# A change to a kernel

A Trainium2 kernel in Tile. Each change is traced through the code before it is run; then its result is given, and at the end why.

## The inputs

From the reference program:

~~~python
kernel_name = 'mk_seq_preln_d2_jaxref_r4_bf4af1'
~~~

The reference program's inputs, by name, type and shape:

~~~text
L0_attn_x: float32 [8, 512, 256]
L0_attn_W_in: float32 [256, 1024]
L0_attn_conv_k: float32 [4, 256, 512]
L0_attn_conv_b: float32 [512]
L0_attn_W_x: float32 [512, 96]
L0_attn_W_dt: float32 [64, 512]
L0_attn_b_dt: float32 [512]
L0_attn_A_log: float32 [512, 16]
L0_attn_D: float32 [512]
L0_attn_W_out: float32 [512, 256]
L0_ffn_ln1_w: float32 [256]
L0_ffn_ln1_b: float32 [256]
L0_ffn_ln2_w: float32 [256]
L0_ffn_ln2_b: float32 [256]
L0_ffn_conv_w: float32 [256, 1, 3]
L0_ffn_attn_w: float32 [256, 768]
L0_ffn_proj_w: float32 [256, 256]
L0_ffn_router_w: float32 [256, 4]
L0_ffn_expert_wv: float32 [4, 256, 2048]
L0_ffn_expert_proj: float32 [4, 1024, 256]
L1_attn_W_in: float32 [256, 1024]
L1_attn_conv_w: float32 [512, 1, 4]
L1_attn_ln_gamma: float32 [512]
L1_attn_ln_beta: float32 [512]
L1_attn_W_xproj: float32 [512, 33]
L1_attn_A_param: float32 [512, 16]
L1_attn_D: float32 [512]
L1_attn_W_out: float32 [512, 256]
L1_ffn_Wg: float32 [16, 256]
L1_ffn_bias_corr: float32 [16]
L1_ffn_W1: float32 [16, 128, 256]
L1_ffn_W2: float32 [16, 256, 128]
L1_ffn_Ws1: float32 [256, 256]
L1_ffn_Ws2: float32 [256, 256]
~~~

## The kernel

This version passes the check below. Parts that the changes do not touch are left out, as marked.

~~~python
from contextlib import ExitStack
import numpy as np
import concourse.bass as bass
import concourse.tile as tile
from concourse import mybir
from concourse._compat import with_exitstack
F32 = mybir.dt.float32
F32R = mybir.dt.float32r
BF16 = mybir.dt.bfloat16
I32 = mybir.dt.int32
U32 = mybir.dt.uint32
AF = mybir.ActivationFunctionType
ALU = mybir.AluOpType
AX = mybir.AxisListType
PSUM = bass.MemoryType.PSUM
DRAM = bass.MemoryType.DRAM
P = 128
B, T, C = 8, 512, 256
NT = T // P
NC = B * NT
DI = 512
NS = 16
NH, HD = 16, 16
E1, F1 = 4, 1024
E2, F2, K2 = 16, 128, 4
NB1 = NC + E1 - 1
EPS = 1e-5
NEG = -1e30
C_ID, C_SEL, C_COS, C_SIN, C_IOTA, C_PART, C_END = np.cumsum([0, 128, 128, NT * 8, NT * 16, 128, 1]).tolist()
C_TRI, C_MQK, C_MKQ, C_ALL = np.cumsum([C_END, 128, 128, 128]).tolist()
def shape_constants():
    c = np.zeros((P, C_ALL), np.float32)
    i = np.arange(P)
    c[:, C_ID:C_SEL] = np.eye(P)
    c[:, C_TRI:C_MQK] = i[:, None] < i[None, :]
    c[:, C_MQK:C_MKQ] = np.where(i[None, :] > i[:, None], NEG, 0.0)
    c[:, C_MKQ:C_ALL] = np.where(i[None, :] < i[:, None], NEG, 0.0)
    for q in range(4):
        c[i, C_SEL + 32 * q + 8 * q + i // NS] = 1.0
    inv = (1.0 / 10000.0 ** (np.arange(0, HD, 2, dtype=np.float32) / HD)).astype(np.float32)
    f = np.arange(T, dtype=np.float32)[:, None] * inv
    f = f.reshape(NT, P, 8).transpose(1, 0, 2)
    c[:, C_COS:C_SIN] = np.cos(f).reshape(P, -1)
    sin = np.sin(f)
    c[:, C_SIN:C_IOTA] = np.stack([-sin, sin], 2).reshape(P, -1)
    c[:, C_IOTA:C_PART] = np.arange(128)
    c[:, C_PART] = i
    return c
@with_exitstack
def body(ctx: ExitStack, tc: tile.TileContext, g: dict):
    nc = tc.nc
    PE, ACT, DVE, POOL, SP = nc.tensor, nc.scalar, nc.vector, nc.gpsimd, nc.sync
    n_ = [0]
    def nm(s):
        n_[0] += 1
        return f"{s}_{n_[0]}"
    class Pool:
        def __init__(self, stack, name, space=None, **tags):
            k = {} if space is None else {"space": space}
            self.pool = stack.enter_context(tc.tile_pool(name=name, bufs=1, **k))
            self.tags = tags
        def __call__(self, tag, n=None, dt=F32, p=P):
            size, bufs = self.tags[tag]
            t = self.pool.tile([P, size], dt, tag=tag, bufs=bufs, name=nm(tag))
            return t[0:p, 0 : n or size]
    def small(pool, shape, dt=F32, tag=None, bufs=2):
        tag = tag or "sm" + "_".join(map(str, shape)) + str(dt).split(".")[-1]
        return pool.tile(shape, dt, tag=tag, bufs=bufs, name=nm("sm"))
    kp = ctx.enter_context(tc.tile_pool(name="const", bufs=1))
    dp = ctx.enter_context(tc.tile_pool(name="scratch", bufs=1, space=DRAM))
    def sm(*a, **k):
        return small(sp, *a, **k)
    def scratch(name, shape):
        return dp.tile(shape, F32, name=name)
    def split(hi, lo, src):
        ACT.copy(hi, src)
        DVE.tensor_tensor(lo, src, hi.bitcast(F32), ALU.subtract)
    con = kp.tile([P, C_END], F32, name="con")
    SP.dma_start(con, g["consts"][:, 0:C_END])
# ... lines 80 to 85 left out
    c16 = kp.tile([P, 512], BF16, name="c16")
    tri16, mqk16, mkq16, ident16 = (c16[:, 128 * i : 128 * (i + 1)] for i in range(4))
    mhalf = kp.tile([P, NT], F32, name="mhalf")
    POOL.memset(mhalf, -0.5)
    lg = kp.tile([P, NC, E1], F32, name="lg")
    si1 = kp.tile([P, NC], I32, name="si1")
    def load(pool, name, shape, src):
        t = pool.tile(shape, F32, name=name)
        SP.dma_start(t, src)
        return t
    def by_rows(src):
        return src.rearrange("(k p) m -> p k m", p=P)
    xz_d = scratch("xz_d", [B * T, C])
    n_d = scratch("n_d", [B * T, C])
    back = scratch("back", [NB1 * P, C])
    def rows(dram, b):
        return dram[b * T : (b + 1) * T, :].rearrange("(c p) x -> p c x", p=P)
    def as3(t, n=NT):
        return t.rearrange("p (c x) -> p c x", c=n)
    def rstd_of(mv, n, tag):
        ve = sm([P, n], tag=tag + "ve")
        rs = sm([P, n], tag=tag + "rs")
        POOL.tensor_scalar(ve, mv[:, :, 1], EPS, 1.0, ALU.add, ALU.mult)
        POOL.tensor_tensor(rs, ve, mhalf[:, :n], ALU.pow)
        return rs
    def layernorm(dst, src, tag):
        s3, d3 = as3(src), as3(dst)
        st = sm([P, NT, 6], tag=tag + "st")
        mv = sm([P, NT, 2], tag=tag + "mv")
        for c in range(NT):
            DVE.bn_stats(st[:, c, :], s3[:, c, :])
        for c in range(NT):
            DVE.bn_aggr(mv[:, c, :], st[:, c, :])
        rs = rstd_of(mv, NT, tag)
        for c in range(NT):
            DVE.tensor_scalar(d3[:, c, :], s3[:, c, :], mv[:, c, 0:1], rs[:, c : c + 1], ALU.subtract, ALU.mult)
        return dst
    def transposed(pt, src3, k):
        for c in range(NT):
            PE.transpose(pt[:, c * P : (c + 1) * P], src3[:, c, k * P : (k + 1) * P], ident)
        return pt
    def halves_T(pool, tag, ptag, src, pad):
        hs = [pool(tag, dt=F32R).rearrange("p (k t) -> p k t", k=2) for _ in range(2)]
        if pad:
            for h in hs:
                POOL.memset(h[:, :, 0:pad].bitcast(F32), 0.0)
        for k in range(2):
            pt = transposed(ps(ptag), as3(src), k)
            split(*(h[:, k, pad : pad + 512] for h in hs), pt)
        return hs
    def mm3(out, pairs, start=True, stop=True):
        seq = [x for (lh, ll), (rh, rl) in pairs for x in ((lh, rh), (lh, rl), (ll, rh))]
        for i, (a, b_) in enumerate(seq):
            PE.matmul(out, a, b_, start=start and i == 0, stop=stop and i == len(seq) - 1)
    def silu2(dst, src, th):
        ACT.activation(th, src, AF.Tanh)
        DVE.scalar_tensor_tensor(dst, th, 1.0, src, ALU.add, ALU.mult)
    def project_out(dst, res, yT, w, nk, ptag):
        for c2 in range(2):
            po = ps(ptag)
            for cc in range(2):
                c = 2 * c2 + cc
                for k in range(nk):
                    PE.matmul(
                        po[:, cc * C : (cc + 1) * C],
                        yT[k][:, c * P : (c + 1) * P],
                        w[:, k, :],
                        start=k == 0,
                        stop=k == nk - 1,
                    )
            s = slice(c2 * 512, (c2 + 1) * 512)
            DVE.tensor_tensor(dst[:, s], po, res[:, s], ALU.add)
    def phase1(st):
        A = Pool(
            st,
            "p1",
            w=(1024, 3),
            x=(1024, 1),
            xT=(2 * 516, 2),
            u=(512, 8),
            D=(512, 5),
            du=(512, 5),
            acc=(2048, 1),
            c2=(512, 3),
            bc=(512, 1),
            dA=(512, 3),
            h=(512, 8),
            Bb=(512, 2),
            sr=(512, 2),
            x1=(1024, 2),
            z=(1024, 1),
            mn=(1024, 1),
            hT=(516, 2),
            hc=(512, 1),
            mh=(1024, 2),
            qk=(2048, 1),
            V=(1104, 1),
            st=(2048, 1),
            qkT=(1024, 2),
            rot=(512, 2),
            ex=(512, 5),
        )
        w1 = A.pool
        wx = load(w1, "wx", [P, 4, 96], by_rows(g["L0_attn_W_x"]))
        wdt = w1.tile([97, DI], F32, name="wdt")
        POOL.memset(wdt[0:32, :], 0.0)
        SP.dma_start(wdt[32:96, :], g["L0_attn_W_dt"])
        SP.dma_start(wdt[96:97, :], g["L0_attn_b_dt"])
        wo0 = load(w1, "wo0", [P, 4, C], by_rows(g["L0_attn_W_out"]))
        A0 = load(w1, "A0", [P, 4, NS], by_rows(g["L0_attn_A_log"]))
        ACT.activation(A0, A0, AF.Exp)
        DVE.tensor_scalar(A0, A0, -1.0, None, ALU.mult)
        D0 = load(w1, "D0", [P, 4], g["L0_attn_D"])
        ln1w, ln1b, ln2w, ln2b = (load(w1, n, [P, 2], g[f"L0_ffn_{n}"]) for n in ("ln1_w", "ln1_b", "ln2_w", "ln2_b"))
        cw3 = load(w1, "cw3", [P, 2, 3], g["L0_ffn_conv_w"])
        wproj = load(w1, "wproj", [P, 2, C], by_rows(g["L0_ffn_proj_w"]))
        wrt = load(w1, "wrt", [P, 2, E1], by_rows(g["L0_ffn_router_w"]))
        cbias = w1.tile([33, DI], F32R, name="cbias")
        ones_r = w1.tile([33, 2], F32R, name="ones_r")
        wqkv = w1.tile([P, 2, 2, 768], F32R, name="wqkv")
        wconv = scratch("wconv", [8, P, 1024])
        wres = scratch("wres", [2, P, 1024])
        srd = [scratch(f"srd_{i}", [P, NT, 512]) for i in range(2)]
        bcd = [scratch(f"bcd_{i}", [NS, 512]) for i in range(2)]
        def prepare():
            t = A("c2", 384)
            SP.dma_start(t, g["consts"][:, C_END:C_ALL])
            DVE.tensor_copy(c16[:, 0:384], t)
            DVE.tensor_copy(ident16, ident)
            brow = A("c2", p=1)
            SP.dma_start(brow, g["L0_attn_conv_b"])
            DVE.tensor_scalar(brow, brow, 0.5, None, ALU.mult)
            zero = A("c2", p=33)
            POOL.memset(zero, 0.0)
            DVE.tensor_copy(cbias, zero)
            ACT.copy(cbias[0:1, :], brow)
            DVE.tensor_tensor(brow, brow, cbias[0:1, :].bitcast(F32), ALU.subtract)
            ACT.copy(cbias[32:33, :], brow)
            DVE.tensor_scalar(ones_r, zero[:, 0:2], 1.0, None, ALU.add)
            wiT = as3(A("acc"))[:, :, 0:C]
            SP.dma_start(wiT, by_rows(g["W_inT"]))
            for oc in range(4):
                gi = oc // 2
                for kk in range(2):
                    kt = A("h").rearrange("p (k c m) -> p k c m", k=2, c=2)
                    for k in range(2):
                        SP.dma_start(
                            kt[:, k],
                            g["L0_attn_conv_k"][2 * kk + k, :, oc * P : (oc + 1) * P].rearrange("(c p) m -> p c m", p=P),
                        )
                    wh = A("w", dt=F32R)
                    for k in range(2):
                        pw = ps("a")
                        for m in range(2):
                            for c in range(2):
                                PE.matmul(
                                    pw[:, m * P : (m + 1) * P],
                                    wiT[:, gi * 2 + c, m * P : (m + 1) * P],
                                    kt[:, k, c],
                                    start=c == 0,
                                    stop=c == 1,
                                )
                        wf = A("c2", 256)
                        ACT.mul(wf, pw[:, 0:256], 0.5)
                        split(wh[:, k * 256 : (k + 1) * 256], wh[:, 512 + k * 256 : 512 + (k + 1) * 256], wf)
                    SP.dma_start(wconv[2 * oc + kk], wh.bitcast(F32))
            for k in range(2):
                wh = A("w", dt=F32R)
                w = A("c2")
                SP.dma_start(w, g["L0_attn_W_in"][k * P : (k + 1) * P, 512:1024])
                DVE.tensor_scalar(w, w, 0.5, None, ALU.mult)
                split(wh[:, 0:512], wh[:, 512:1024], w)
                SP.dma_start(wres[k], wh.bitcast(F32))
            for k in range(2):
                w = A("mh", 768)
                SP.dma_start(w, g["L0_ffn_attn_w"][k * P : (k + 1) * P, :])
                split(wqkv[:, 0, k], wqkv[:, 1, k], w)
        def L0_attn(b):
            xt = A("x")
            SP.dma_start(as3(xt), g["L0_attn_x"][b].rearrange("(c p) x -> p c x", p=P))
            layernorm(xt, xt, "la")
            xh, xl = halves_T(A, "xT", "a", xt, 3)
            u = [A("u") for _ in range(4)]
            for oc in range(4):
                ws = []
                for kk in range(2):
                    wf = A("w", dt=F32R)
                    SP.dma_start(wf.bitcast(F32), wconv[2 * oc + kk])
                    ws.append(wf.rearrange("p (s k c m) -> p s k c m", s=2, k=2, c=2))
                pc = ps("a")
                PE.matmul(
# ... lines 277 to 295 left out
            POOL.memset(dbc[96:97, :], 1.0)
            ACT.copy(dbc[0:96, :], pd[0:96, :])
            Bd = bcd[b % 2]
            SP.dma_start(Bd, dbc[0:16, :])
            Ct = sm([P, NT, NS], tag="Ct")
            pt = ps("a")
            for c in range(NT):
                PE.transpose(pt[:, c * 32 : (c + 1) * 32], dbc[0:32, c * P : (c + 1) * P], ident[0:32, 0:32])
            DVE.tensor_copy(Ct, pt[:, 0:128].rearrange("p (c n) -> p c n", c=NT)[:, :, 16:32])
            delta, du = [], []
            for k in range(4):
                pe = ps("a")
                PE.matmul(pe, wdt[:, k * P : (k + 1) * P], dbc, start=True, stop=True)
                d = A("D")
                ACT.activation(d, pe, AF.Exp)
                POOL.tensor_scalar(d, d, 1.0, 0.0, ALU.min, ALU.max)
                ACT.activation(d, d, AF.Ln, bias=1.0)
                POOL.tensor_scalar(d, d, 0.1, 1e-3, ALU.min, ALU.max)
                du_ = A("du")
                POOL.tensor_tensor(du_, d, u[k], ALU.mult)
                delta.append(d)
                du.append(du_)
            ws = []
            for k in range(2):
                wf = A("w", dt=F32R)
                SP.dma_start(wf.bitcast(F32), wres[k])
                ws.append(wf)
            for o in range(4):
                pr = ps("a")
                os_ = slice(o * P, (o + 1) * P)
                lo_ = slice(512 + o * P, 512 + (o + 1) * P)
                mm3(pr, [((ws[k][:, os_], ws[k][:, lo_]), (xh[:, k, 3:515], xl[:, k, 3:515])) for k in range(2)])
                sr = A("c2")
                silu2(sr, pr, sr)
                SP.dma_start(srd[b % 2][:, o, :], sr)
            acc = A("acc").rearrange("p (c d) -> p c d", c=NT)
            for n in range(NS):
                Bb = A("Bb")
                SP.dma_start(Bb, Bd[n : n + 1, :].to_broadcast([P, 512]))
                hs = []
                for k in range(4):
                    dA = A("dA")
                    ACT.activation(dA, delta[k], AF.Exp, scale=A0[:, k, n : n + 1])
                    h = A("h")
                    POOL.tensor_tensor(h, Bb, du[k], ALU.mult)
                    DVE.tensor_tensor_scan(h, dA, h, 0.0, ALU.mult, ALU.add)
                    hs.append(h)
                for c in range(NT):
                    pt = ps("s")
                    for k in range(4):
                        PE.transpose(pt[:, k * P : (k + 1) * P], hs[k][:, c * P : (c + 1) * P], ident)
                    Cn = Ct[:, c, n : n + 1]
                    if n == 0:
                        ACT.mul(acc[:, c, :], pt, Cn)
                    else:
                        DVE.scalar_tensor_tensor(acc[:, c, :], pt, Cn, acc[:, c, :], ALU.mult, ALU.add)
            for k in range(4):
                sr = A("sr")
                SP.dma_start(sr, srd[b % 2][:, k, :])
                pt = transposed(ps("s"), acc, k)
                DVE.scalar_tensor_tensor(u[k], u[k], D0[:, k : k + 1], pt, ALU.mult, ALU.add)
                POOL.tensor_tensor(u[k], u[k], sr, ALU.mult)
            x1 = A("x1")
            SP.dma_start(as3(x1), g["L0_attn_x"][b].rearrange("(c p) x -> p c x", p=P))
            project_out(x1, x1, u, wo0, 4, "s")
            return x1
        def L0_mha(b, x1):
            z = layernorm(A("z"), x1, "lm")
            h = layernorm(A("mn"), z, "lm")
            hp = [A("mh", dt=F32R).rearrange("p (k t) -> p k t", k=2) for _ in range(2)]
            for k in range(2):
                hT = A("hT")
                POOL.memset(hT[:, 0:2], 0.0)
                pt = transposed(ps("m"), as3(h), k)
                ACT.activation(hT[:, 2:514], pt, AF.Identity, bias=ln1b[:, k : k + 1], scale=ln1w[:, k : k + 1])
                hc = A("hc")
                POOL.tensor_scalar(hc, hT[:, 0:512], cw3[:, k, 0:1], 1.0, ALU.mult, ALU.mult)
                for j in (1, 2):
                    DVE.scalar_tensor_tensor(hc, hT[:, j : j + 512], cw3[:, k, j : j + 1], hc, ALU.mult, ALU.add)
                split(hp[0][:, k, :], hp[1][:, k, :], hc)
            qk = A("qk").rearrange("p (c m) -> p c m", c=NT)
            Vf = A("V")
            V = Vf[:, 0 : NT * NH * 17].rearrange("p (c h d) -> p c h d", c=NT, h=NH)
            POOL.memset(Vf, 1.0)
            for c in range(NT):
                cs = slice(c * P, (c + 1) * P)
                hh = [(hp[0][:, k, cs], hp[1][:, k, cs]) for k in range(2)]
                pq = ps("m")
                mm3(pq, [(hh[k], (wqkv[:, 0, k, 0:512], wqkv[:, 1, k, 0:512])) for k in range(2)])
                pv = ps("m", 256)
                mm3(pv, [(hh[k], (wqkv[:, 0, k, 512:768], wqkv[:, 1, k, 512:768])) for k in range(2)])
                ACT.copy(V[:, c, :, 0:HD], pv.rearrange("p (h d) -> p h d", h=NH))
                p4 = pq.rearrange("p (h s f) -> p h s f", h=2 * NH, s=2)
                rot = A("rot")
                r4 = rot.rearrange("p (h s f) -> p h s f", h=2 * NH, s=2)
                for s in range(2):
                    DVE.tensor_tensor(
                        r4[:, :, s, :],
                        p4[:, :, 1 - s, :],
                        sinT[:, c, s, :].unsqueeze(1).to_broadcast([P, 2 * NH, 8]),
                        ALU.mult,
                    )
                q3 = pq.rearrange("p (h f) -> p h f", f=8)
                qo = qk[:, c, :].rearrange("p (h f) -> p h f", f=8)
                DVE.tensor_tensor(qo, q3, cosT[:, c, :].unsqueeze(1).to_broadcast([P, 4 * NH, 8]), ALU.mult)
                POOL.tensor_tensor(qk[:, c, :], qk[:, c, :], rot, ALU.add)
            On = as3(A("mh"))
            for hg in range(4):
                attend(qk, Vf, On, hg)
            oT = A("mh").rearrange("p (k t) -> p k t", k=2)
            for k in range(2):
                ACT.copy(oT[:, k, :], transposed(ps("m"), On, k))
            z1 = z
            project_out(z1, z, [oT[:, k, :] for k in range(2)], wproj, 2, "m")
            POOL.tensor_tensor(x1, x1, z1, ALU.add)
            SP.dma_start(rows(xz_d, b), as3(x1))
            n = layernorm(A("mn"), z1, "lm")
            SP.dma_start(rows(n_d, b), as3(n))
            hs = []
            for k in range(2):
                hT = A("hT", 512)
                pt = transposed(ps("m"), as3(n), k)
                ACT.activation(hT, pt, AF.Identity, bias=ln2b[:, k : k + 1], scale=ln2w[:, k : k + 1])
                hs.append(hT)
            pl = ps("m", NT * E1)
            for c in range(NT):
                for k in range(2):
                    PE.matmul(
                        pl[:, c * E1 : (c + 1) * E1], hs[k][:, c * P : (c + 1) * P], wrt[:, k, :], start=k == 0, stop=k == 1
                    )
            DVE.tensor_copy(lg[:, b * NT : (b + 1) * NT, :].rearrange("p c e -> p (c e)"), pl)
            return z1
        def attend(qk, V, On, hg):
            st = A("st", dt=F32R).rearrange("p (c h m) -> p c h m", c=NT, h=8)
            sf = st.bitcast(F32)
            POOL.memset(sf[:, :, :, 48:64], 0.0)
            POOL.memset(sf[:, :, 4:8, 48:49], -1.0)
            qT = A("qkT", dt=F32R).rearrange("p (r t) -> p r t", r=2)
            kT = A("qkT", dt=F32R).rearrange("p (r t) -> p r t", r=2)
            for i, (hi2, lo) in enumerate(((32, 16), (16, 32))):
                src = qk[:, :, i * 256 + hg * 64 : i * 256 + hg * 64 + 64].rearrange("p c (h d) -> p c h d", h=4)
                hs = slice(4 * i, 4 * i + 4)
                ACT.copy(st[:, :, hs, 0:16], src)
                ACT.copy(st[:, :, hs, hi2 : hi2 + 16], src)
                POOL.tensor_tensor(st[:, :, hs, lo : lo + 16], src, sf[:, :, hs, 0:16], ALU.subtract)
            for i, dst in enumerate((qT, kT)):
                for r in range(2):
                    pt = ps("m")
                    h = 4 * i + 2 * r
                    for c in range(NT):
                        PE.transpose(
                            pt[:, c * P : (c + 1) * P],
                            sf[:, c, h : h + 2, :].rearrange("p h m -> p (h m)"),
                            ident,
                        )
                    ACT.copy(dst[:, r, :], pt)
            at = lambda i: (64 * (i // 2), i % 2)
            mx = sm([P, NT, 4], tag="mx")
            for c in range(NT):
                n = (c + 1) * P
                per = min(2, 512 // n)
                for h0 in range(0, 4, per):
                    pS = ps("m")
                    for i in range(per):
                        r0, r = at(h0 + i)
                        o = pS[:, i * n : (i + 1) * n]
                        PE.matmul(
                            o, qT[r0 : r0 + 48, r, c * P : n], kT[r0 : r0 + 48, r, 0:n], start=True, stop=False
                        )
                        PE.matmul(o[:, n - P : n], ident16, mqk16, start=False, stop=True)
                    DVE.tensor_reduce(
                        mx[:, c, h0 : h0 + per],
                        pS[:, 0 : per * n].rearrange("p (h n) -> p h n", h=per),
                        AX.X,
                        ALU.max,
                    )
            pm = ps("m", p=4)
            for c in range(NT):
                PE.transpose(pm[:, c * P : (c + 1) * P], mx[:, c, :], ident)
            mT = A("rot", dt=F32R, p=4)
            DVE.tensor_copy(mT, pm)
            for i in range(4):
                r0, r = at(i)
                SP.dma_start(qT[r0 + 48 : r0 + 49, r, :].bitcast(F32), mT[i : i + 1, :].bitcast(F32))
            po = ps("o")
            for c in range(NT):
                n = T - c * P
                per = min(2, 512 // n)
                pT = []
                for h0 in range(0, 4, per):
                    pS = ps("m")
                    for i in range(per):
                        r0, r = at(h0 + i)
                        o = pS[:, i * n : (i + 1) * n]
                        PE.matmul(
                            o,
                            kT[r0 : r0 + 49, r, c * P : (c + 1) * P],
                            qT[r0 : r0 + 49, r, c * P : T],
                            start=True,
                            stop=False,
                        )
                        PE.matmul(o[:, 0:P], ident16, mkq16, start=False, stop=True)
                    ex = A("ex")
                    ACT.activation(ex[:, 0 : per * n], pS[:, 0 : per * n], AF.Exp, scale=0.25)
                    for i in range(per):
                        j = 2 * ((h0 + i) % 2) + (h0 + i) // 2
                        pT.append((j, ex[:, i * n : (i + 1) * n]))
                def av(j, p):
                    at_ = (c * NH + hg * 4 + j) * 17
                    return PE.matmul(
                        po[32 * j : 32 * j + 32, c * P : T], V[:, at_ : at_ + 32], p, start=c == 0, stop=c == NT - 1
                    )
                first = av(*pT.pop())
                with tc.issue_after(first.ins):
                    for x in pT:
                        av(*x)
            oT = A("rot")
            ACT.copy(oT, po)
            pt = ps("m")
            for c in range(NT):
                PE.transpose(pt[:, c * P : (c + 1) * P], oT[:, c * P : (c + 1) * P], ident)
            p4 = pt.rearrange("p (c h d) -> p c h d", c=NT, h=4)
            rec = sm([P, NT, 4, 1], tag="rec")
            DVE.reciprocal(rec, p4[:, :, :, 16:17])
            DVE.tensor_tensor(
                On[:, :, hg * 64 : hg * 64 + 64].rearrange("p c (h d) -> p c h d", h=4),
                p4[:, :, :, 0:HD],
                rec.to_broadcast([P, NT, 4, HD]),
                ALU.mult,
            )
        prepare()
        x1 = L0_attn(0)
        for b in range(B):
            nxt = L0_attn(b + 1) if b + 1 < B else None
            if dbg is not None:
                SP.dma_start(dbg[0, b].rearrange("(c p) x -> p c x", p=P), as3(x1))
            z1 = L0_mha(b, x1)
            if dbg is not None:
                SP.dma_start(dbg[1, b].rearrange("(c p) x -> p c x", p=P), as3(z1))
            x1 = nxt
    def phase2(st):
        A = Pool(
            st,
            "p2",
            w=(2048, 9),
            xg=(256, 3),
            hT=(256, 3),
            th=(512, 4),
            yT=(1024, 3),
# ... lines 545 to 549 left out
        r1 = lambda shape, dt=F32: w2.tile(shape, dt, name=nm("r1"))
        ones16 = r1([P, P], BF16)
        POOL.memset(ones16, 1.0)
        flat = lambda t: t.rearrange("p c e -> p (c e)")
        tt = DVE.tensor_tensor
        mx = r1([P, NC, 1])
        DVE.tensor_reduce(mx, lg, AX.X, ALU.max)
        oh = r1([P, NC, E1])
        tt(oh, lg, mx.to_broadcast([P, NC, E1]), ALU.is_equal)
        used = r1([P, NC, 1])
        DVE.tensor_copy(used, oh[:, :, 0:1])
        for e in range(1, E1):
            tt(oh[:, :, e : e + 1], oh[:, :, e : e + 1], used, ALU.is_gt)
            tt(used, oh[:, :, e : e + 1], used, ALU.max)
        oh16 = r1([P, NC * E1], BF16)
        DVE.tensor_copy(oh16, flat(oh))
# ... lines 566 to 571 left out
        one = r1([P, NC])
# ... lines 573 to 576 left out
        DVE.tensor_copy(cnt, rank[:, NC - 1, :])
        tt(rank, rank, tot, ALU.subtract)
        tt(flat(rank), flat(rank), pr, ALU.add)
        th = r1([P, NC])
        DVE.tensor_scalar(th, iota[:, 0:NC], float(P), None, ALU.mult)
        cmp = r1([P, E1, NC])
        tt(cmp, cnt.unsqueeze(2).to_broadcast([P, E1, NC]), th.unsqueeze(1).to_broadcast([P, E1, NC]), ALU.is_gt)
        nb = r1([P, E1])
        DVE.tensor_reduce(nb, cmp, AX.X, ALU.add)
# ... lines 586 to 590 left out
        tt(
            c2,
            iota[:, 0:NB1].unsqueeze(2).to_broadcast([P, NB1, E1 - 1]),
            s0[:, 1:E1].unsqueeze(1).to_broadcast([P, NB1, E1 - 1]),
            ALU.is_ge,
        )
        eid = r1([P, NB1])
        DVE.tensor_reduce(eid, c2, AX.X, ALU.add)
        widx = r1([P, NB1], I32)
        DVE.tensor_scalar(widx, eid, float(P), part, ALU.mult, ALU.add)
        DVE.tensor_scalar(s0, s0, float(P), None, ALU.mult)
        tt(rank, rank, s0.unsqueeze(1).to_broadcast([P, NC, E1]), ALU.add)
        tt(rank, rank, oh, ALU.mult)
        sl = r1([P, NC])
# ... lines 605 to 609 left out
        blk, row = r1([P, NC, 1]), r1([P, NC, 1])
        DVE.tensor_copy(blk, blk_i.unsqueeze(2))
        DVE.tensor_copy(row, row_i.unsqueeze(2))
        rows16 = A("big", dt=BF16).rearrange("p (c r) -> p c r", c=NC)
        for c in range(0, NC, 8):
            n = slice(c, c + 8)
            tt(
                rows16[:, n],
                iota.unsqueeze(1).to_broadcast([P, 8, P]),
                row[:, n].to_broadcast([P, 8, P]),
                ALU.is_equal,
            )
        ohb = r1([P, NC, NB1])
        tt(
            ohb,
            iota[:, 0:NB1].unsqueeze(1).to_broadcast([P, NC, NB1]),
            blk.to_broadcast([P, NC, NB1]),
            ALU.is_equal,
        )
        tok16 = r1([P, NC, 2, NB1], BF16)
        DVE.tensor_scalar(tok16[:, :, 0, :], ohb, part, None, ALU.mult)
        tt(tok16[:, :, 1, :], ohb, iota[:, 0:NC].unsqueeze(2).to_broadcast([P, NC, NB1]), ALU.mult)
        pt = ps("a", 2 * NB1)
        for c in range(NC):
# ... lines 634 to 638 left out
        ti = r1([P, NB1], I32)
        DVE.scalar_tensor_tensor(ti, pt[:, NB1:], float(P), tk, ALU.mult, ALU.add)
        for j in range(NB1):
            xg = A("xg")
            POOL.indirect_dma_start(xg, None, n_d, on_rows(ti[:, j : j + 1]))
            ws = []
            for q in range(3):
                w = A("w")
                POOL.indirect_dma_start(w, None, g[f"moe1_w{q}"], on_rows(widx[:, j : j + 1]))
                ws.append(w)
            pt = ps("a", 256)
            hT = A("hT").rearrange("p (k t) -> p k t", k=2)
            for k in range(2):
                o = pt[:, k * P : (k + 1) * P]
                PE.transpose(o, xg[:, k * P : (k + 1) * P], ident)
                ACT.activation(hT[:, k, :], o, AF.Identity, bias=ln2b[:, k : k + 1], scale=ln2w[:, k : k + 1])
            yT = A("yT").rearrange("p (f t) -> p f t", f=8)
            for q in range(2):
                w = ws[q].rearrange("p (k v f) -> p k v f", k=2, v=2)
                pg, pv = ps("m"), ps("s")
                for v, pd in enumerate((pg, pv)):
                    for f in range(4):
                        for k in range(2):
                            PE.matmul(
                                pd[:, f * P : (f + 1) * P],
                                w[:, k, v, f * P : (f + 1) * P],
                                hT[:, k, :],
                                start=k == 0,
                                stop=k == 1,
# ... lines 668 to 676 left out
            yo = A("yo")
            ACT.mul(yo, po, 0.5)
            SP.dma_start(back[j * P : (j + 1) * P, :], yo)
    def on_rows(ap):
        return bass.IndirectOffsetOnAxis(ap=ap, axis=0)
    def phase3(st):
        A = Pool(
            st,
            "p3",
            lx=(1024, 3),
# ... lines 687 to 705 left out
        zero16 = w3.tile([P, P], BF16, name="zero16")
# ... lines 707 to 712 left out
        wxp = w3.tile([P, 4, 65], F32, name="wxp")
# ... lines 714 to 721 left out
        ACT.activation(A1, A1, AF.Ln, bias=1.0)
        DVE.tensor_scalar(A1, A1, 0.1, 10.0, ALU.max, ALU.min)
        DVE.tensor_scalar(A1, A1, -1.0, None, ALU.mult)
        ws2 = load(w3, "ws2", [P, 2, C], g["L1_ffn_Ws2"])
        bcor = load(w3, "bcor", [P, E2], g["L1_ffn_bias_corr"].to_broadcast([P, E2]))
        w2e = load(w3, "w2e", [P, E2, C], g["W2T"])
        wl1 = w3.tile([P, 2, 2, 1024], F32R, name="wl1")
        w1e = w3.tile([P, 2, E2, 256], F32R, name="w1e")
        ws1 = w3.tile([P, 2, 512], F32R, name="ws1")
        wg = w3.tile([P, 2, 2 * E2], F32R, name="wg")
# ... lines 732 to 736 left out
        for q in range(4):
            w = A("lx")
            SP.dma_start(w, g["W1T"][:, q * 1024 : (q + 1) * 1024])
            s = slice(4 * q, 4 * q + 4)
            split(*(w1e[:, i, s].rearrange("p e m -> p (e m)") for i in range(2)), w)
        w = A("f")
# ... lines 743 to 745 left out
        split(wg[:, 0], wg[:, 1], w[:, 512 : 512 + 2 * E2])
        bcs = [scratch(f"bcs_{i}", [17, 512]) for i in range(2)]
        cwd = [scratch(f"cwd_{i}", [E2, 512]) for i in range(2)]
        def L1_attn(b):
            x2 = A("lx")
            SP.dma_start(as3(x2), rows(xz_d, b))
            for c in range(NT):
                y = A("ly")
                POOL.indirect_dma_start(y, None, back, on_rows(si1[:, b * NT + c : b * NT + c + 1]))
                xs = x2[:, c * C : (c + 1) * C]
                POOL.tensor_tensor(xs, xs, y, ALU.add)
            if dbg is not None:
                SP.dma_start(dbg[2, b].rearrange("(c p) x -> p c x", p=P), as3(x2))
            xn = layernorm(A("ln"), x2, "la")
            xh, xl = halves_T(A, "lT", "a", xn, 0)
            hx = A("hx").rearrange("p (k t) -> p k t", k=4)
            sz = A("sz").rearrange("p (k t) -> p k t", k=4)
            def project(o):
                pc = ps("a")
                os_ = slice(o * P, (o + 1) * P)
                mm3(pc, [((wl1[:, 0, k, os_], wl1[:, 1, k, os_]), (xh[:, k, :], xl[:, k, :])) for k in range(2)])
                return pc
            for k in range(4):
                pc = project(k)
                xp = A("xp")
                POOL.memset(xp[:, 0:3], 0.0)
                ACT.copy(xp[:, 3:515], pc)
                POOL.tensor_scalar(hx[:, k, :], xp[:, 0:512], cw4[:, k, 0:1], 1.0, ALU.mult, ALU.mult)
                for j in range(1, 4):
# ... lines 775 to 783 left out
            for c in range(NT):
                pt = ps("a")
                for k in range(4):
                    PE.transpose(pt[:, k * P : (k + 1) * P], hx[:, k, c * P : (c + 1) * P], ident)
                st = sm([P, 6], tag="bns1")
                DVE.bn_stats(st, pt)
                DVE.bn_aggr(mv[:, c, :], st)
                ACT.copy(xt[:, c, :], pt)
            rs = rstd_of(mv, NT, "la")
            for c in range(NT):
                DVE.tensor_scalar(xt[:, c, :], xt[:, c, :], mv[:, c, 0:1], rs[:, c : c + 1], ALU.subtract, ALU.mult)
            xc = A("xc").rearrange("p (k t) -> p k t", k=4)
            for k in range(4):
# ... lines 797 to 801 left out
            cm = A("ls", p=NS)
            ACT.copy(cm, px[32:48, :])
            DVE.tensor_tensor(cm, px[0:16, :], cm, ALU.mult)
            dl = A("ls", p=1)
            DVE.tensor_scalar(dl, px[64:65, :], 30.0, None, ALU.min)
            ACT.activation(dl, dl, AF.Exp)
            ACT.activation(dl, dl, AF.Ln, bias=1.0)
            DVE.tensor_scalar(dl, dl, 1e-6, 10.0, ALU.max, ALU.min)
            Bd = bcs[b % 2]
            SP.dma_start(Bd[0:16, :], cm)
# ... lines 812 to 826 left out
                    def add(j, e):
                        return PE.matmul(pG[32 * j : 32 * j + 32, :], sel[:, q, :], e, start=q == 0, stop=q == 3)
# ... lines 829 to 865 left out
            def out_product(gT, w, last):
                for c in range(NT):
                    PE.matmul(
                        po[c // 2][:, (c % 2) * C : (c % 2 + 1) * C],
                        gT[:, c * P : (c + 1) * P],
                        w,
                        start=False,
                        stop=last and c % 2 == 1,
                        skip_group_check=True,
                    )
# ... lines 876 to 976 left out
        before = w3.tile([P, 16], F32, name="before")
# ... lines 978 to 987 left out
    dbg = g.get("dbg")
# ... lines 989 to 992 left out
    ):
        with ExitStack() as st:
            sp = st.enter_context(tc.tile_pool(name="small", bufs=2))
# ... lines 996 to 1029 left out
def build(nc, arrays, debug=False):
    g = {}
    for k, v in arrays.items():
        h = nc.dram_tensor(f"in_{k}", v.shape, mybir.dt.from_np(v.dtype), kind="ExternalInput").ap()
        g[k] = h
    g["out"] = nc.dram_tensor("out_0_dram", (B, T, C), F32, kind="ExternalOutput").ap()
    if debug:
        g["dbg"] = nc.dram_tensor("dbg", (4, B, T, C), F32, kind="ExternalOutput").ap()
    with tile.TileContext(nc, schedule_with_timeline_sim=True) as tc:
        body(tc, g)
def kernel(**inputs):
    import concourse.bacc as _bacc
    from concourse.bass_utils import run_bass_kernel_spmd as _run
    nc = _bacc.Bacc("TRN2", target_bir_lowering=False, num_devices=1)
    arrays = lay_out(inputs)
    build(nc, arrays)
    r = _run(nc, [{f"in_{k}": v for k, v in arrays.items()}], core_ids=[0])
    return r.results[0]["out_0_dram"]
~~~

## The check

Each version is built for the chip and then run in the instruction-level simulator with its race detector on. The run must end, and the outputs must be finite and agree with the reference within bounds. A version can fail by a data race, a semaphore race, a deadlock, NaN or inf, wrong values, a read of memory that it has not written, or a refusal by the build. The simulator fills memory that was never written with NaN and refuses most reads of bytes that still belong to an earlier tile. Tile gives a tile its slot at its first write; tiles of one tag take their slots in the order in which the code first writes them, while other ready work may be reordered; a deadlock over slots is found when the kernel is built. The race detector takes semaphore waits and drains, with what follows from them, as order. Queue order serves between TensorE's matmuls and transposes, except in the row-tile case below; on another engine it does not order a compute instruction's write after an earlier compute instruction's read, whatever the distance. It also counts as data races, when nothing orders them, two engines on one PSUM bank and 32-partition quadrant, reads included; two matmuls from different row tiles of one tiling mode into one bank and quadrant; and two Pool instructions in which different Q7 cores both read or both write the same 16 partitions, the cores being counted from each operand's start partition. A wait on an engine's compute instruction covers its earlier compute instructions. Most reads of SBUF or PSUM bytes last written under another tensor's name are refused, padding included.

## Change 1, to the kernel above

~~~diff
--- before.py
+++ after.py
@@ -25,6 +25,7 @@
 E2, F2, K2 = 16, 128, 4
 NB1 = NC + E1 - 1
 EPS = 1e-5
+DT_LO, DT_HI = float(np.expm1(1e-3)), float(np.expm1(0.1))
 NEG = -1e30
 C_ID, C_SEL, C_COS, C_SIN, C_IOTA, C_PART, C_END = np.cumsum([0, 128, 128, NT * 8, NT * 16, 128, 1]).tolist()
 C_TRI, C_MQK, C_MKQ, C_ALL = np.cumsum([C_END, 128, 128, 128]).tolist()
@@ -162,28 +163,27 @@
             w=(1024, 3),
             x=(1024, 1),
             xT=(2 * 516, 2),
-            u=(512, 8),
-            D=(512, 5),
-            du=(512, 5),
-            acc=(2048, 1),
+            u=(512, 4),
+            D=(512, 7),
+            du=(512, 7),
             c2=(512, 3),
             bc=(512, 1),
             dA=(512, 3),
             h=(512, 8),
             Bb=(512, 2),
+            acc=(2048, 1),
+            hC=(512, 2),
             sr=(512, 2),
+            sv=(512, 1),
             x1=(1024, 2),
             z=(1024, 1),
             mn=(1024, 1),
-            hT=(516, 2),
-            hc=(512, 1),
+            t5=(516, 4),
             mh=(1024, 2),
             qk=(2048, 1),
             V=(1104, 1),
-            st=(2048, 1),
             qkT=(1024, 2),
-            rot=(512, 2),
-            ex=(512, 5),
+            ex=(512, 4),
         )
         w1 = A.pool
         wx = load(w1, "wx", [P, 4, 96], by_rows(g["L0_attn_W_x"]))
@@ -205,7 +205,9 @@
         wqkv = w1.tile([P, 2, 2, 768], F32R, name="wqkv")
         wconv = scratch("wconv", [8, P, 1024])
         wres = scratch("wres", [2, P, 1024])
-        srd = [scratch(f"srd_{i}", [P, NT, 512]) for i in range(2)]
+        stack_ = w1.tile([P, NT, 4, 64], F32R, name="stack")
+        POOL.memset(stack_.bitcast(F32)[:, :, :, 48:64], -1.0)
+        srd = [scratch(f"srd_{i}", [2, P, 4, 512]) for i in range(2)]
         bcd = [scratch(f"bcd_{i}", [NS, 512]) for i in range(2)]
         def prepare():
             t = A("c2", 384)
@@ -260,7 +262,7 @@
                 w = A("mh", 768)
                 SP.dma_start(w, g["L0_ffn_attn_w"][k * P : (k + 1) * P, :])
                 split(wqkv[:, 0, k], wqkv[:, 1, k], w)
-        def L0_attn(b):
+        def L0_in(b):
             xt = A("x")
             SP.dma_start(as3(xt), g["L0_attn_x"][b].rearrange("(c p) x -> p c x", p=P))
             layernorm(xt, xt, "la")
@@ -308,11 +310,11 @@
                 PE.matmul(pe, wdt[:, k * P : (k + 1) * P], dbc, start=True, stop=True)
                 d = A("D")
                 ACT.activation(d, pe, AF.Exp)
-                POOL.tensor_scalar(d, d, 1.0, 0.0, ALU.min, ALU.max)
+                DVE.tensor_scalar(d, d, DT_HI, DT_LO, ALU.min, ALU.max)
                 ACT.activation(d, d, AF.Ln, bias=1.0)
-                POOL.tensor_scalar(d, d, 0.1, 1e-3, ALU.min, ALU.max)
                 du_ = A("du")
                 POOL.tensor_tensor(du_, d, u[k], ALU.mult)
+                ACT.mul(u[k], u[k], D0[:, k : k + 1])
                 delta.append(d)
                 du.append(du_)
             ws = []
@@ -327,7 +329,12 @@
                 mm3(pr, [((ws[k][:, os_], ws[k][:, lo_]), (xh[:, k, 3:515], xl[:, k, 3:515])) for k in range(2)])
                 sr = A("c2")
                 silu2(sr, pr, sr)
-                SP.dma_start(srd[b % 2][:, o, :], sr)
+                SP.dma_start(srd[b % 2][0, :, o, :], sr)
+                POOL.tensor_tensor(u[o], u[o], sr, ALU.mult)
+                SP.dma_start(srd[b % 2][1, :, o, :], u[o])
+            return delta, du, Ct
+        def L0_scan(b, delta, du, Ct):
+            Bd = bcd[b % 2]
             acc = A("acc").rearrange("p (c d) -> p c d", c=NT)
             for n in range(NS):
                 Bb = A("Bb")
@@ -347,28 +354,34 @@
                     Cn = Ct[:, c, n : n + 1]
                     if n == 0:
                         ACT.mul(acc[:, c, :], pt, Cn)
+                    elif c == NT - 1:
+                        hC = A("hC")
+                        ACT.mul(hC, pt, Cn)
+                        POOL.tensor_tensor(acc[:, c, :], acc[:, c, :], hC, ALU.add)
                     else:
                         DVE.scalar_tensor_tensor(acc[:, c, :], pt, Cn, acc[:, c, :], ALU.mult, ALU.add)
+            y = []
             for k in range(4):
-                sr = A("sr")
-                SP.dma_start(sr, srd[b % 2][:, k, :])
-                pt = transposed(ps("s"), acc, k)
-                DVE.scalar_tensor_tensor(u[k], u[k], D0[:, k : k + 1], pt, ALU.mult, ALU.add)
-                POOL.tensor_tensor(u[k], u[k], sr, ALU.mult)
+                sr, sv, yk = A("sr"), A("sv"), A("h")
+                SP.dma_start(sr, srd[b % 2][0, :, k, :])
+                SP.dma_start(sv, srd[b % 2][1, :, k, :])
+                DVE.tensor_tensor(yk, transposed(ps("s"), acc, k), sr, ALU.mult)
+                POOL.tensor_tensor(yk, yk, sv, ALU.add)
+                y.append(yk)
             x1 = A("x1")
             SP.dma_start(as3(x1), g["L0_attn_x"][b].rearrange("(c p) x -> p c x", p=P))
-            project_out(x1, x1, u, wo0, 4, "s")
+            project_out(x1, x1, y, wo0, 4, "s")
             return x1
         def L0_mha(b, x1):
             z = layernorm(A("z"), x1, "lm")
             h = layernorm(A("mn"), z, "lm")
             hp = [A("mh", dt=F32R).rearrange("p (k t) -> p k t", k=2) for _ in range(2)]
             for k in range(2):
-                hT = A("hT")
+                hT = A("t5")
                 POOL.memset(hT[:, 0:2], 0.0)
                 pt = transposed(ps("m"), as3(h), k)
                 ACT.activation(hT[:, 2:514], pt, AF.Identity, bias=ln1b[:, k : k + 1], scale=ln1w[:, k : k + 1])
-                hc = A("hc")
+                hc = A("t5", 512)
                 POOL.tensor_scalar(hc, hT[:, 0:512], cw3[:, k, 0:1], 1.0, ALU.mult, ALU.mult)
                 for j in (1, 2):
                     DVE.scalar_tensor_tensor(hc, hT[:, j : j + 512], cw3[:, k, j : j + 1], hc, ALU.mult, ALU.add)
@@ -386,7 +399,7 @@
                 mm3(pv, [(hh[k], (wqkv[:, 0, k, 512:768], wqkv[:, 1, k, 512:768])) for k in range(2)])
                 ACT.copy(V[:, c, :, 0:HD], pv.rearrange("p (h d) -> p h d", h=NH))
                 p4 = pq.rearrange("p (h s f) -> p h s f", h=2 * NH, s=2)
-                rot = A("rot")
+                rot = A("t5", 512)
                 r4 = rot.rearrange("p (h s f) -> p h s f", h=2 * NH, s=2)
                 for s in range(2):
                     DVE.tensor_tensor(
@@ -413,7 +426,7 @@
             SP.dma_start(rows(n_d, b), as3(n))
             hs = []
             for k in range(2):
-                hT = A("hT", 512)
+                hT = A("t5", 512)
                 pt = transposed(ps("m"), as3(n), k)
                 ACT.activation(hT, pt, AF.Identity, bias=ln2b[:, k : k + 1], scale=ln2w[:, k : k + 1])
                 hs.append(hT)
@@ -426,29 +439,25 @@
             DVE.tensor_copy(lg[:, b * NT : (b + 1) * NT, :].rearrange("p c e -> p (c e)"), pl)
             return z1
         def attend(qk, V, On, hg):
-            st = A("st", dt=F32R).rearrange("p (c h m) -> p c h m", c=NT, h=8)
-            sf = st.bitcast(F32)
-            POOL.memset(sf[:, :, :, 48:64], 0.0)
-            POOL.memset(sf[:, :, 4:8, 48:49], -1.0)
-            qT = A("qkT", dt=F32R).rearrange("p (r t) -> p r t", r=2)
-            kT = A("qkT", dt=F32R).rearrange("p (r t) -> p r t", r=2)
+            sf = stack_.bitcast(F32)
+            qkT = []
             for i, (hi2, lo) in enumerate(((32, 16), (16, 32))):
                 src = qk[:, :, i * 256 + hg * 64 : i * 256 + hg * 64 + 64].rearrange("p c (h d) -> p c h d", h=4)
-                hs = slice(4 * i, 4 * i + 4)
-                ACT.copy(st[:, :, hs, 0:16], src)
-                ACT.copy(st[:, :, hs, hi2 : hi2 + 16], src)
-                POOL.tensor_tensor(st[:, :, hs, lo : lo + 16], src, sf[:, :, hs, 0:16], ALU.subtract)
-            for i, dst in enumerate((qT, kT)):
+                ACT.copy(stack_[:, :, :, 0:16], src)
+                ACT.copy(stack_[:, :, :, hi2 : hi2 + 16], src)
+                POOL.tensor_tensor(stack_[:, :, :, lo : lo + 16], src, sf[:, :, :, 0:16], ALU.subtract)
+                dst = A("qkT", dt=F32R).rearrange("p (r t) -> p r t", r=2)
                 for r in range(2):
                     pt = ps("m")
-                    h = 4 * i + 2 * r
                     for c in range(NT):
                         PE.transpose(
                             pt[:, c * P : (c + 1) * P],
-                            sf[:, c, h : h + 2, :].rearrange("p h m -> p (h m)"),
+                            sf[:, c, 2 * r : 2 * r + 2, :].rearrange("p h m -> p (h m)"),
                             ident,
                         )
                     ACT.copy(dst[:, r, :], pt)
+                qkT.append(dst)
+            qT, kT = qkT
             at = lambda i: (64 * (i // 2), i % 2)
             mx = sm([P, NT, 4], tag="mx")
             for c in range(NT):
@@ -472,11 +481,12 @@
             pm = ps("m", p=4)
             for c in range(NT):
                 PE.transpose(pm[:, c * P : (c + 1) * P], mx[:, c, :], ident)
-            mT = A("rot", dt=F32R, p=4)
+            mT = A("t5", 512, dt=F32R, p=4)
             DVE.tensor_copy(mT, pm)
-            for i in range(4):
-                r0, r = at(i)
-                SP.dma_start(qT[r0 + 48 : r0 + 49, r, :].bitcast(F32), mT[i : i + 1, :].bitcast(F32))
+            for i in range(2):
+                SP.dma_start(
+                    qT[64 * i + 48 : 64 * i + 49].bitcast(F32), mT[2 * i : 2 * i + 2, :].bitcast(F32).unsqueeze(0)
+                )
             po = ps("o")
             for c in range(NT):
                 n = T - c * P
@@ -509,7 +519,7 @@
                 with tc.issue_after(first.ins):
                     for x in pT:
                         av(*x)
-            oT = A("rot")
+            oT = A("t5", 512)
             ACT.copy(oT, po)
             pt = ps("m")
             for c in range(NT):
@@ -524,14 +534,18 @@
                 ALU.mult,
             )
         prepare()
-        x1 = L0_attn(0)
-        for b in range(B):
-            nxt = L0_attn(b + 1) if b + 1 < B else None
-            if dbg is not None:
-                SP.dma_start(dbg[0, b].rearrange("(c p) x -> p c x", p=P), as3(x1))
-            z1 = L0_mha(b, x1)
-            if dbg is not None:
-                SP.dma_start(dbg[1, b].rearrange("(c p) x -> p c x", p=P), as3(z1))
+        show = lambda i, b, t: dbg is None or SP.dma_start(dbg[i, b].rearrange("(c p) x -> p c x", p=P), as3(t))
+        into = L0_in(0)
+        x1 = None
+        for b in range(B + 1):
+            nxt = None
+            if b < B:
+                nxt = L0_scan(b, *into)
+                show(0, b, nxt)
+            if b > 0:
+                show(1, b - 1, L0_mha(b - 1, x1))
+            if b + 1 < B:
+                into = L0_in(b + 1)
             x1 = nxt
     def phase2(st):
         A = Pool(
~~~

### Trace

1. The hunks, in order.
- `DT_LO, DT_HI`: expm1 of 1e-3 and of 0.1.
- Tags: u 8→4, D and du 5→7, new hC(512,2), sv(512,1), t5(516,4). hT, hc, rot and st are gone, and ex goes 5→4.
- `stack_` is one persistent [128,4,4,64] F32R tile with columns 48:64 set to -1; srd becomes [2,P,4,512].
- L0_attn is split into L0_in and L0_scan. The clamp moves before the Ln, `u` is scaled by D0, and sr and u·sr go to DRAM.
- Scan: chunk 3 accumulates through ACT, `hC` and POOL into `acc`. The final y is built in h tiles.
- L0_mha: hT, hc and rot move to t5.
- attend: one half-size stack is reused for q and k; the four row-48 DMAs become two with `unsqueeze(0)`; ex has four slots.
- The driver loop now runs scan(b), mha(b-1), in(b+1).

2. Clamp. The old result is ln(1+clamp(e^x,0,1)) clamped to [1e-3,0.1]. The new one is `DVE.tensor_scalar(d, d, DT_HI, DT_LO, ALU.min, ALU.max)`, then Ln with bias 1. ln(1+expm1(0.1))=0.1 and ln(1+expm1(1e-3))=1e-3. The logarithm is monotone, so both agree up to rounding.

3. Output algebra. Old: (u·D0 + scan)·sr. New: `ACT.mul(u[k], u[k], D0...)` comes after `du_` has read u[k], then `POOL.tensor_tensor(u[o], u[o], sr, ALU.mult)` is stored at srd[1], and sr at srd[0]. Scan computes yk = scanT·sr + sv, which is the same sum. Does ACT overwrite u[k] before POOL has read it? Both are accesses of one Tile tile in program order, so a semaphore is placed for the write after read. The DVE product has one PSUM input and one SBUF input, and POOL touches SBUF only. Both are legal.

4. Chunk 3 of acc. At n=0, ACT writes `acc[:, 3, :]`. For n=1..15, ACT reads PSUM into hC and POOL adds hC to acc. POOL operands start at partition 0, so each Q7 core keeps its own 16 partitions. At n=1, POOL reads acc written by ACT, a tracked dependency. At n=15, the transposes of acc follow. The value is the same as the fused form.

5. Slots, in code order. L0_in(b+1) writes four u; the u of b had their last reader, the srd[1] DMA, inside L0_in(b). Four slots suffice. D and du: four live until scan(b) ends, and in(b+1) is written after scan(b), so at most four are live against seven slots. Ct has two slots and one live. x1: scan(b) writes x1(b) while x1(b-1) waits for mha(b-1), two live in two slots. h: y takes four of eight after the last hs are read. sr and sv are used one k at a time.

6. t5 has four slots. The first loop holds hT and hc; rot is one per c; mT and then oT are single; the final hs hold two. Never more than two are live. hT columns 0:2 come from the memset and 2:514 from the activation; the reads reach 513.

7. ex has four slots. For c=0, n=512 gives per=1 and four ex tiles, all live when `av` starts: exactly four. For c=1, n=384, per=1 and four again. The first of these waits for an `av` of c=0, which precedes it in code and needs nothing of c=1. For c=2 and c=3, per=2 and two tiles. `issue_after` adds only TensorE edges from the first `av` to later ones. No cycle.

8. Since each tag is first written in code order and the live counts fit, the earliest unissued instruction can always obtain its slot. Tile deadlock is closed for the printed tags.

9. Space in bytes per partition: u -8192, D and du +8192, hC +4096, sv +2048, hT -4128, hc -2048, rot -4096, st -8192, t5 +8256, ex -2048, stack_ +4096. The sum is -2016, so it shrinks.

10. Shared stack. For q (i=0), high parts go to 0:16 and 32:48, low to 16:32. For k (i=1), high goes to 0:16 and 16:32, low to 32:48. All 48 columns are rewritten in both. Are the q transposes finished before k overwrites the columns? They read `sf[:, c, 2 * r : 2 * r + 2, :]` of the same tile, so Tile orders that write after the read. Columns 48:64 are -1 from the one memset and nothing rewrites them. kT row 48 must be -1, and it is. qT row 48 was 0 and is now -1, but the first pass reads only `r0 : r0 + 48` and the second reads it after the DMA. Rows 49..63 are in no matmul.

11. The row-48 DMA. Destination `qT[64 * i + 48 : 64 * i + 49]` is [1,2,512]. The source `mT[2 * i : 2 * i + 2, :]` is [2,512], unsqueezed to [1,2,512]. at(0)=(0,0), at(1)=(0,1), at(2)=(64,0), at(3)=(64,1): i=0 sends mT rows 0,1 to r=0,1 of partition 48, and i=1 sends rows 2,3 to partition 112. The logical mapping is right.

12. Does the source obey the partition rule? The Trainium skill's DMA page says an SBUF-side pattern whose non-leading dim steps whole partitions is mis-addressed, the partition being taken from dim 0. Here dim 0 has count 1 and dim 1 steps one row, 516 elements. Taken literally, the second row would be read at partition 2i, 2064 bytes further on, in the neighbouring slot: a refused read. If the size-1 dim is dropped before the instruction, the source is [2 rows, 512], with the partition leading, and is correct. The same page works out the engine split from the slowest non-size-1 dim, which hints at unit dims being immaterial but does not settle this. The printed lines leave it open.

13. Driver. b=0: scan(0), no mha, in(1). b=4: scan(4), mha(3), in(5). b=7: scan(7), mha(6), no in. b=8: only mha(7,x1). All eight batches get both parts. `bcd[b % 2]` is written in in(b) and read in scan(b), before in(b+1). srd likewise.

14. Part of L0_attn is left out; its u and dbc uses lie before the split, and nothing printed in scan needs a name local to L0_in beyond the three returned.

15. Weighing: arithmetic, slots, space and orders close. The riskiest access is the source with `unsqueeze(0)`; its leading dim is of size one and the next is the true partition step, which probably normalises to a legal pattern. If it does not, the first failure would be a read outside mT. The forecast is a pass, with that reservation.

Verdict before the run: it passes the check (chance of passing: 62 in 100).

### Result

The version was refused by the build.

~~~text
ValueError: I-2826: neuron-cc cannot compile the DMA traced at kernel.py:487. Its source access pattern on t5_708_2824 is [[1, 1], [516, 2], [1, 512]] ([step, count] in elements, after Bass reshaped it to match the other side), starting at element 0. Dim 0 has a step of 1, but dim 0 on SB visits partitions, which are 516 elements apart in this tensor. To stay inside one partition, make that partition dim 0 with a count of 1 and put the steps in later dims, for example tile[p : p + 1, :].rearrange("o (a b) -> o a b", b=...). To visit several partitions, step a multiple of 516 elements, or issue one DMA for each step of dim 0.
  line 1060, in kernel: r = _run(nc, [{f"in_{k}": v for k, v in arrays.items()}], core_ids=[0])
~~~

## Trying a fix

Step 12 left this fault open. The refused source `[[1, 1], [516, 2], [1, 512]]` is `mT[2 * i : 2 * i + 2, :].bitcast(F32).unsqueeze(0)`: 516 is the `t5` row pitch, now in dim 1, behind a unit dim of step 1. Each DMA must read one row, partition leading.

~~~diff
--- before.py
+++ after.py
@@ -484,8 +484,7 @@
             mT = A("t5", 512, dt=F32R, p=4)
             DVE.tensor_copy(mT, pm)
-            for i in range(2):
-                SP.dma_start(
-                    qT[64 * i + 48 : 64 * i + 49].bitcast(F32), mT[2 * i : 2 * i + 2, :].bitcast(F32).unsqueeze(0)
-                )
+            for i in range(4):
+                r0, r = at(i)
+                SP.dma_start(qT[r0 + 48 : r0 + 49, r, :].bitcast(F32), mT[i : i + 1, :].bitcast(F32))
             po = ps("o")
             for c in range(NT):
~~~

Each of the four DMAs names one source partition and one destination partition, the form that passed before the change, so the refused pattern is gone. The single-row sources stay within 512 of the 516 columns. No tile or byte is added. The build stopped at line 1060, after tracing and before the simulator, so races and values of the shared stack, the new scan and the driver order are still untested; the slot counts close on the printed lines, which favours a pass. Chance of passing: 82 in 100.

The patched version passed the check.

The pass confirms that this source was the fault and shows the rest of the change within the check; it was not run on a chip. The patch cures the fault but gives up the merge of four DMAs into two. "Each DMA must read one row" is false: the message allows "several partitions" by a step that is a multiple of 516 in dim 0. No other printed DMA needs mending.

## Why change 1 failed

The message gives the deciding rule: dim 0 of an SBUF access visits partitions, so its step must be a whole number of rows, or it must be the partition dim with count 1 and later dims that stay inside the partition. The Trainium skill's DMA page likewise takes the partition from dim 0 only. Before the change, `mT[i : i + 1, :]` named one partition in dim 0, so no partition step could fall in a later dim.

On a chip. The build refuses this version, so no program exists and nothing reaches a chip.

The trace in hindsight. Step 12 found the right access and the right rule, then left it open: "If the size-1 dim is dropped before the instruction". Step 15 turned this into "which probably normalises to a legal pattern". Nothing printed says that a unit dim is dropped. The support offered, the slowest non-size-1 dim, concerns how a DMA is spread over engines, not which dim gives the partition. The changed line itself puts a unit dim in front of the partition step, which was enough to forecast a failure at this DMA.

Step 12 also named "a refused read" as the failure if the pattern stood; the build refused the pattern first. Step 11's mapping of rows to heads is sound as logic, but says nothing about legality. The sum of -2016 bytes in step 9 and the `ex` count in step 7 recount correctly, and the patched version, which keeps both, passed.

To carry over. When a change merges DMAs and adds `unsqueeze(0)` to an SBUF slice of several partitions to match shapes, write out each side's [step, count] list and check that the partition step is still in dim 0. Do not assume that a unit dim in front is dropped.
